# A change to a kernel

A Trainium2 kernel in Tile. Each change is traced through the code before it is run; then its result is given, and at the end why.

## The inputs

The reference program's inputs, by name, type and shape:

~~~text
x: float32 [4, 64, 256, 256]
L0_conv_c1_w: float32 [64, 64, 3, 3]
L0_conv_c1_b: float32 [64]
L0_conv_c2_w: float32 [128, 64]
L0_conv_c2_b: float32 [128]
L0_conv_sh_w: float32 [64, 1, 1, 3]
L0_conv_sh_b: float32 [64]
L0_conv_sv_w: float32 [64, 1, 3, 1]
L0_conv_sv_b: float32 [64]
L0_conv_gate_w: float32 [3, 64]
L0_conv_e0_w1: float32 [2, 64]
L0_conv_e0_b1: float32 [2]
L0_conv_e0_w2: float32 [2, 64]
L0_conv_e0_b2: float32 [2]
L0_conv_e0_w3: float32 [64, 2]
L0_conv_e0_b3: float32 [64]
L0_conv_e1_w1: float32 [4, 64]
L0_conv_e1_b1: float32 [4]
L0_conv_e1_w2: float32 [4, 64]
L0_conv_e1_b2: float32 [4]
L0_conv_e1_w3: float32 [64, 4]
L0_conv_e1_b3: float32 [64]
L0_conv_e2_w1: float32 [8, 64]
L0_conv_e2_b1: float32 [8]
L0_conv_e2_w2: float32 [8, 64]
L0_conv_e2_b2: float32 [8]
L0_conv_e2_w3: float32 [64, 8]
L0_conv_e2_b3: float32 [64]
L0_conv_proj_w: float32 [64, 64]
L0_conv_proj_b: float32 [64]
L1_conv_w1: float32 [64, 64, 3, 3]
L1_conv_b1: float32 [64]
L1_conv_gamma1: float32 [64]
L1_conv_beta1: float32 [64]
L1_conv_w2: float32 [64, 64, 3, 3]
L1_conv_b2: float32 [64]
L1_conv_gamma2: float32 [64]
L1_conv_beta2: float32 [64]
~~~

## The kernel

This version passes the check below. Lines that stand in the diff are not repeated here, as marked.

~~~python
# ... lines 1 to 5 stand in the diff
from concourse._compat import with_exitstack
F32 = mybir.dt.float32
F32R = mybir.dt.float32r
AF = mybir.ActivationFunctionType
ALU = mybir.AluOpType
AX = mybir.AxisListType
PSUM = bass.MemoryType.PSUM
DRAM = bass.MemoryType.DRAM
B, C, H, W = 4, 64, 256, 256
P = 128
NPAIR = H // 2
NSKEW = NPAIR + 1
PW = W + 2
# ... lines 19 to 24 stand in the diff
LOWS = (2, 4, 8)
NLOW = sum(LOWS)
GN_EPS = 1e-5
BN_EPS = 1e-5
KEEP = 14
QMAX = 127.0
ROUND = 12582912.0
# ... lines 32 to 38 stand in the diff
    stat = ctx.enter_context(tc.tile_pool(name="stat", bufs=2))
    ring = ctx.enter_context(tc.tile_pool(name="ring", bufs=3))
    psum = ctx.enter_context(tc.tile_pool(name="psum", bufs=1, space=PSUM))
    dram = ctx.enter_context(tc.tile_pool(name="dram", bufs=1, space=DRAM))
    BANKS = {"c": 2, "a": 2, "p": 1, "k": 1, "o": 2}
    def bank(tag, name):
# ... lines 45 to 56 stand in the diff
    def split_tiles(pool, name):
        tiles = [
            [pool.tile([P, CPAIR + 1, PW], F32R, name=f"half_{name}{i}{j}", bufs=1) for j in range(2)]
            for i in range(2)
        ]
        for t in (*tiles[0], *tiles[1]):
            nc.gpsimd.memset(t.bitcast(F32)[:, :, 0 : PW : PW - 1], 0.0)
        return tiles
    halves = split_tiles(layers.enter_context(tc.tile_pool(name="halves1", bufs=1)), "1")
    work = layers.enter_context(tc.tile_pool(name="work", bufs=2))
    def chunk_out(name, tag, bufs):
        return work.tile([P, CPAIR, W], F32, tag=tag, name=name, bufs=bufs)
    low = work.tile([P, NG // 4, GF], F32, name="low", bufs=1)
    plan = defaultdict(list)
    def at(step, order, call, *args):
        plan[step, order].append((call, args))
    eps = const.tile([P, 1], F32, name="eps")
    nc.vector.memset(eps, GN_EPS)
    eps_bn = const.tile([P, 1], F32, name="eps_bn")
    nc.vector.memset(eps_bn, BN_EPS)
    ones = const.tile([P, P], F32, name="ones")
    nc.vector.memset(ones, 1.0)
    zeros = const.tile([P, PW], F32, name="zeros")
    nc.vector.memset(zeros, 0.0)
    m128 = const.tile([P, io["m128"].shape[1]], F32, name="m128")
    def c128(name):
        return m128[:, col128[name][0] : col128[name][1]]
    def conv_weights(w):
# ... lines 85 to 95 stand in the diff
    wq = {n: const.tile([P, 6 * P], F32R, name=f"{n}_q") for n in ("w1", "w2")}
    w_scale = {n: column(f"scale_{n}") for n in ("w1", "w2")}
    sh = c128("sh")
    def weights():
        mset_t = chunk_out("mset", "o", 3)
        mset = flat(mset_t)[:, 0 : io["mset"].shape[1]]
        nc.sync.dma_start(mset, io["mset"])
        m64_t = chunk_out("m64", "o", 3)
        m64 = flat(m64_t)[0:C, 0 : io["m64"].shape[1]]
        nc.sync.dma_start(m64, io["m64"])
        def cset(name):
# ... lines 107 to 114 stand in the diff
        nc.vector.tensor_scalar(tap_bias, sv_sum, sh_bias, c128("sv_b"), ALU.mult, ALU.add)
        for i in range(2):
            nc.vector.tensor_scalar(end[:, i : i + 1], sh[:, 2 * i : 2 * i + 1], c128("c2_ba"), None, ALU.mult)
        nc.vector.tensor_scalar(ends, end, sv_sum, None, ALU.mult)
        nc.vector.tensor_scalar(outer, zeros[:, 0:W], sh_bias, None, ALU.add)
        nc.vector.tensor_tensor(outer[:, 0 : W : W - 1], outer[:, 0 : W : W - 1], end, ALU.subtract)
        nc.vector.tensor_scalar(outer, outer, c128("sv_outer"), None, ALU.mult)
# ... lines 122 to 129 stand in the diff
        ps = bank("o", "ps_pw3")
        nc.tensor.matmul(ps[:, 0, 0:C], c64("w3"), c64("proj_t")[:, 0:C], start=True, stop=True)
        nc.vector.tensor_copy(pw3, ps[:, 0, 0:C])
        ps = bank("o", "ps_pb3")
        nc.tensor.matmul(ps[:, 0, 0:3], c64("proj_t"), c64("b3"), start=True, stop=True)
        nc.vector.tensor_copy(pb3, ps[:, 0, 0:3])
        for name in ("w1", "w2"):
            w = cset(name)
            top = stat.tile([P, 1], F32, tag="s1", name=f"top_{name}")
            nc.vector.tensor_reduce(top, w, AX.X, ALU.max, apply_absolute_value=True)
            top_all = stat.tile([P, 1], F32, tag="s2", name=f"top_all_{name}")
            nc.gpsimd.partition_all_reduce(top_all, top, P, bass_isa.ReduceOp.max)
            scale = w_scale[name]
            nc.vector.tensor_scalar(scale, top_all, 1.0 / QMAX, None, ALU.mult)
            inv = stat.tile([P, 1], F32, tag="s3", name=f"inv_{name}")
            nc.vector.reciprocal(inv, scale)
            nc.vector.tensor_scalar(w, w, inv, ROUND, ALU.mult, ALU.add)
            nc.vector.tensor_scalar(w, w, ROUND, None, ALU.subtract)
            nc.vector.tensor_scalar(wq[name], w, QMAX, -QMAX, ALU.min, ALU.max)
    def combine(mv, n, avg, eps_t, out, name):
        mean = out[:, 0:1]
        ps = bank("k", f"ps_m_{name}")
        nc.tensor.matmul(ps[:, 0, 0:n], avg, mv[:, :, 0], start=True, stop=True)
        nc.vector.tensor_reduce(mean, ps[:, 0, 0:n], AX.X, ALU.add)
        nc.vector.tensor_scalar(mean, mean, 1.0 / n, None, ALU.mult)
        d = stat.tile([P, n], F32, tag="cd", name=f"d_{name}")
        nc.vector.tensor_scalar(d, mv[:, :, 0], mean, None, ALU.subtract)
        nc.vector.tensor_tensor(d, d, d, ALU.mult)
        nc.vector.tensor_tensor(d, d, mv[:, :, 1], ALU.add)
        ps = bank("p", f"ps_v_{name}")
        nc.tensor.matmul(ps[:, 0, 0:n], avg, d, start=True, stop=True)
        var = stat.tile([P, 1], F32, tag="cv", name=f"var_{name}")
        nc.vector.tensor_reduce(var, ps[:, 0, 0:n], AX.X, ALU.add)
        nc.scalar.activation(var, var, AF.Sqrt, bias=eps_t, scale=1.0 / n)
        nc.vector.reciprocal(out[:, 1:2], var)
    def group_norm(st, avg, out, name):
        mv = stat.tile([P, 1, 2], F32, tag="mv", name=f"mv_{name}")
        nc.vector.bn_aggr(mv[:, 0, :], flat(st))
        combine(mv, 1, avg, eps, out, name)
    def convolve(ps, w, tiles, i, n, matrices=(0, 1)):
        w = conv_weights(w)
        terms = [(kx, m, t) for m in matrices for kx in range(3) for t in tiles]
        for j, (kx, m, t) in enumerate(terms):
            nc.tensor.matmul(
                ps[:, 0:n, :],
                w[:, kx, m, :],
                t[:, i + m : i + m + n, kx : kx + W],
                start=(j == 0),
                stop=(j == len(terms) - 1),
            )
    def prepare(halves, y, k, a=0, e=CPAIR + 1):
        upper, lower = (t[:, a:e, 1 : 1 + W] for t in halves[k % 2])
        nc.scalar.activation(upper, y[:, a:e, :], AF.Copy)
        nc.vector.tensor_tensor(lower, y[:, a:e, :], upper.bitcast(F32), ALU.subtract)
    gn1, gn2, c1s, c1_bias = {}, {}, {}, {}
    bn1 = const.tile([P, B, 2], F32, name="bn1")
    bn2 = const.tile([P, B, 2], F32, name="bn2")
    st_x, x_in = {}, {}
    def stats_load(b, k, tag, bufs):
        x_in[b, k] = chunk_out(f"xs_in_{b}_{k}", tag, bufs)
        nc.sync.dma_start(flat(x_in[b, k]), x_s[b][:, k * CPAIR * W : (k + 1) * CPAIR * W])
    def stats_group(b, g):
        if g == 0:
            st_x[b] = stat.tile([P, NG, 6], F32, tag="st_x", name=f"st_x{b}")
        t = x_in[b, g // CG]
        i = g % CG * GP
        nc.vector.bn_stats(st_x[b][:, g, :], t[:, i : i + GP, :])
    def stats_end(b):
        own = stat.tile([P, 2], F32, tag="gx", name=f"gx_{b}")
        group_norm(st_x.pop(b), c128("avgx"), own, f"x{b}")
        gn1[b] = stat.tile([P, 2], F32, tag="gn1", name=f"gn1_{b}")
# ... lines 201 to 300 stand in the diff
            nc.tensor.matmul(
                flat(ps)[32 * q : 32 * q + 32], c128("e_w1"), xss.pop((b, 4 * j + q)), start=True, stop=True
            )
        nc.vector.scalar_tensor_tensor(low[:, j, :], flat(ps), c128("e_b1"), k_sb.pop((b, j)), ALU.add, ALU.mult)
    wm, out_bias, ys, st_y = {}, {}, {}, {}
    def gate(b):
        psum_t = stat.tile([P, 1], F32, tag="s1", name=f"psum_{b}")
        nc.vector.tensor_reduce(psum_t, pooled.pop(b), AX.X, ALU.add)
        spread = stat.tile([P, P], F32, tag="spread", name=f"spread_{b}", bufs=1)
        nc.vector.tensor_scalar(spread, ones, psum_t, 1.0 / (H * W), ALU.mult, ALU.mult)
        ps = bank("o", f"ps_g_{b}")
        nc.tensor.matmul(ps[:, 0, 0:3], spread, c128("gate"), start=True, stop=True)
        lg = stat.tile([P, 3], F32, tag="lg", name=f"lg_{b}")
        nc.vector.tensor_copy(lg, ps[:, 0, 0:3])
        mx = stat.tile([P, 1], F32, tag="s2", name=f"mx_{b}")
        nc.vector.tensor_reduce(mx, lg, AX.X, ALU.max)
        nc.vector.tensor_scalar(lg, lg, mx, None, ALU.subtract)
        g = stat.tile([P, 3], F32, tag="gate", name=f"gate_{b}")
        nc.scalar.activation(g, lg, AF.Exp)
        tot = stat.tile([P, 1], F32, tag="s3", name=f"tot_{b}")
        nc.vector.tensor_reduce(tot, g, AX.X, ALU.add)
        nc.vector.reciprocal(tot, tot)
        nc.vector.tensor_scalar(g, g, tot, None, ALU.mult)
        keep = stat.tile([P, 3], F32, tag="keep", name=f"keep_{b}")
        beat = stat.tile([P, 2], F32, tag="beat", name=f"beat_{b}")
        for e in range(3):
            for n, o in enumerate(j for j in range(3) if j != e):
                nc.vector.tensor_tensor(
                    beat[:, n : n + 1], g[:, o : o + 1], g[:, e : e + 1], ALU.is_ge if o < e else ALU.is_gt
                )
            nc.vector.tensor_tensor(keep[:, e : e + 1], beat[:, 0:1], beat[:, 1:2], ALU.mult)
        nc.vector.tensor_scalar(keep, keep, -1.0, 1.0, ALU.mult, ALU.add)
        nc.vector.tensor_tensor(g, g, keep, ALU.mult)
        wm[b] = stat.tile([P, 2, C], F32, tag="wm", name=f"wm_{b}")
        for par in range(2):
            pick = stat.tile([P, 3], F32, tag="pick", name=f"pick_{b}_{par}")
            nc.vector.tensor_tensor(pick, g, c128(f"of_{par}"), ALU.mult)
            row = stat.tile([P, 1], F32, tag="row", name=f"row_{b}_{par}")
            nc.vector.tensor_reduce(row, pick, AX.X, ALU.add)
            nc.vector.tensor_scalar(wm[b][:, par, :], pw3, row, None, ALU.mult)
        pick = stat.tile([P, 3], F32, tag="pick", name=f"pick_{b}_b")
        nc.vector.tensor_tensor(pick, g, pb3, ALU.mult)
        out_bias[b] = stat.tile([P, 1], F32, tag="ob", name=f"ob_{b}")
        nc.vector.tensor_reduce(out_bias[b], pick, AX.X, ALU.add)
        nc.vector.tensor_tensor(out_bias[b], out_bias[b], c128("proj_b"), ALU.add)
    def out_load(b, k):
        ys[b, k] = chunk_out(f"y_{b}_{k}", "o", 3)
        nc.sync.dma_start(ys[b, k], t1_d[b][:, k * CPAIR : (k + 1) * CPAIR, :])
    def out_groups(b, j):
        if j == 0:
            st_y[b] = stat.tile([P, NG, 6], F32, tag="st_y", name=f"st_y{b}", bufs=1)
        pss = []
        for g in (2 * j, 2 * j + 1):
            q = slice(32 * (g % 4), 32 * (g % 4) + 32)
            ps = bank("o", f"ps_o_{b}_{g}")
# ... lines 356 to 367 stand in the diff
        nc.vector.tensor_scalar(gn2[b][:, 2:3], gn2[b][:, 0:1], gn2[b][:, 1:2], -1.0, ALU.mult, ALU.mult)
    y_in, h_out, st_h = {}, {}, {}
    def conv1_load(b, k):
        y = y_in[b, k] = dense_in(f"yn_{b}_{k}", CPAIR + 1)
        a = 1 if k == 0 else 0
        nc.sync.dma_start(y[:, a : CPAIR + 1, :], y_d[b][:, k * CPAIR + a - 1 : (k + 1) * CPAIR, :])
    def conv1_prepare(b, k):
        y = y_in.pop((b, k))
        a = 1 if k == 0 else 0
        if k == 0:
            nc.gpsimd.memset(y[:, 0, :], 0.0)
        nc.scalar.activation(y[:, a:, :], y[:, a:, :], AF.Identity, bias=gn2[b][:, 2:3], scale=gn2[b][:, 1:2])
        prepare(halves, y, k)
    def conv1(b, s):
        if s == 0:
            st_h[b] = stat.tile([P, NG + 1, 6], F32, tag="st_h", name=f"st_h{b}")
        k, i = s // CG, s % CG * GP
        st = st_h[b]
        ps = bank("ca"[s % 2], f"ps_h_{b}_{s}")
        if s < NG:
            if i == 0:
                h_out[b] = chunk_out(f"h1_{b}_{k}", "s", 2)
            h = h_out[b][:, i : i + GP, :]
            convolve(ps, wq["w1"], halves[k % 2], i, GP)
            nc.scalar.activation(h, ps, AF.Identity, bias=c128("b1"), scale=w_scale["w1"])
            if s == 0:
                nc.vector.bn_stats(st[0:C, NG, :], h[0:C, 0, :])
                nc.vector.bn_stats(st[:, 0, :], h[:, 1, :])
            else:
                nc.vector.bn_stats(st[:, s, :], h)
            if s % CG == CG - 1:
                nc.scalar.dma_start(h1_d[b][:, k * CPAIR : (k + 1) * CPAIR, :], h_out.pop(b))
        else:
            h = stat.tile([P, 1, W], F32, tag="h_end", name=f"h_end_{b}")
            convolve(ps, wq["w1"], halves[(NCH - 1) % 2], CPAIR, 1, (0,))
            nc.scalar.activation(h, ps[:, 0:1, :], AF.Identity, bias=c128("b1"), scale=w_scale["w1"])
            nc.vector.bn_stats(st[C:P, NG, :], h[C:P, 0, :])
            nc.scalar.dma_start(h1_d[b][:, NPAIR:NSKEW, :], h)
            nc.vector.bn_aggr(bn1[:, b, :], flat(st_h.pop(b)))
    for k in range(NCH):
        stats_load(0, k, *(("s", 2), ("o", 3))[k % 2])
        if k == 0:
            nc.sync.dma_start(m128, io["m128"])
        for g in range(k * CG, (k + 1) * CG):
            stats_group(0, g)
    for k in range(2):
        front_load(0, k)
    weights()
# ... lines 416 to 461 stand in the diff
            call(*args)
    def bn_affine(mv, gamma, beta, out, name):
        ms = stat.tile([P, 2], F32, tag="ms", name=f"ms_{name}")
        combine(mv, B, c128("avg2"), eps_bn, ms, name)
        nc.vector.tensor_tensor(out[:, 0:1], ms[:, 1:2], c128(gamma), ALU.mult)
        t = stat.tile([P, 1], F32, tag="s1", name=f"t_{name}")
        nc.vector.tensor_tensor(t, ms[:, 0:1], out[:, 0:1], ALU.mult)
        nc.vector.tensor_tensor(out[:, 1:2], c128(beta), t, ALU.subtract)
    h_in = {}
    chunks = [(b, k) for b in range(B) for k in range(NCH)]
    def conv2_load(i):
        b, k = chunks[i]
        h = h_in[i] = dense_in(f"h_{b}_{k}", CPAIR + 1)
        nc.sync.dma_start(h, h1_d[b][:, k * CPAIR : (k + 1) * CPAIR + 1, :])
    def conv2_prepare(i):
        b, k = chunks[i]
        h = h_in.pop(i)
        cuts = (0, GP + 1, CPAIR + 1) if i == 0 else (0, CPAIR + 1)
        for a, e in zip(cuts, cuts[1:]):
            nc.scalar.activation(h[:, a:e, :], h[:, a:e, :], AF.Relu, bias=ss1[:, 1:2], scale=ss1[:, 0:1])
            if k == 0 and a == 0:
                nc.gpsimd.memset(h[C:P, 0, :], 0.0)
            if k == NCH - 1:
                nc.gpsimd.memset(h[0:C, CPAIR, :], 0.0)
            prepare(halves2, h, k, a, e)
    for i in range(2):
        conv2_load(i)
    ss1 = const.tile([P, 2], F32, name="ss1")
    bn_affine(bn1, "g1", "be1", ss1, "bn1")
    layers.close()
    kept = ctx.enter_context(tc.tile_pool(name="kept", bufs=1, reuse_waits="tile"))
    halves_pool = ExitStack()
    halves2 = split_tiles(
        halves_pool.enter_context(tc.tile_pool(name="halves2", bufs=1, reuse_waits="tile")), "2"
    )
    conv2_prepare(0)
    h2 = {}
    def chunk_h2(b, k):
        h2[b, k] = kept.tile([P, CPAIR, W], F32, tag="h2", name=f"h2_{b}_{k}", bufs=KEEP)
        return h2[b, k]
    for i, (b, k) in enumerate(chunks):
        if k == 0:
            st = stat.tile([P, NG, 6], F32, tag="st_h", name=f"st_h2_{b}")
        h = chunk_h2(b, k)
        for n in range(CG):
            if n == 0 and i + 2 < len(chunks):
                conv2_load(i + 2)
            if n == 0 and i + 1 < len(chunks):
                conv2_prepare(i + 1)
            ps = bank("ca"[n % 2], f"ps_h2_{b}_{k}_{n}")
            convolve(ps, wq["w2"], halves2[k % 2], n * GP, GP)
            o = h[:, n * GP : (n + 1) * GP, :]
            nc.scalar.activation(o, ps, AF.Identity, bias=c128("b2"), scale=w_scale["w2"])
            nc.vector.bn_stats(st[:, k * CG + n, :], o)
        if i < len(chunks) - KEEP:
            nc.scalar.dma_start(h2_d[b][:, k * CPAIR : (k + 1) * CPAIR, :], h)
            del h2[b, k]
        if k == NCH - 1:
            nc.vector.bn_aggr(bn2[:, b, :], flat(st))
    steps = chunks[-KEEP:] + chunks[:-KEEP]
    shift = const.tile([P, B], F32, name="shift")
    ss2 = const.tile([P, 2], F32, name="ss2")
    y_of = {}
    halves_pool.close()
    end = ctx.enter_context(tc.tile_pool(name="end", bufs=2, reuse_waits="tile"))
    AHEAD = 4
    def end_load(i):
        b, k = steps[i]
        if i % 5 < 3:
            y_of[i] = dense_in(f"y_end_{b}_{k}", CPAIR)
        else:
            y_of[i] = end.tile([P, CPAIR, W], F32, tag="y", name=f"y_end_{b}_{k}")
        nc.sync.dma_start(y_of[i], y_d[b][:, k * CPAIR : (k + 1) * CPAIR, :])
    for i in range(AHEAD):
        end_load(i)
    bn_affine(bn2, "g2", "be2", ss2, "bn2")
    for b in range(B):
        nc.vector.tensor_scalar(shift[:, b : b + 1], gn2[b][:, 2:3], ss2[:, 1:2], None, ALU.add)
    for i, (b, k) in enumerate(steps):
        if i + AHEAD < len(steps):
            end_load(i + AHEAD)
        y, h = y_of.pop(i), h2.pop((b, k))
        v = end.tile([P, CPAIR, W], F32, tag="v", name=f"v_{b}_{k}")
        nc.scalar.activation(v, y, AF.Identity, bias=shift[:, b : b + 1], scale=gn2[b][:, 1:2])
        nc.vector.scalar_tensor_tensor(h, h, ss2[:, 0:1], v, ALU.mult, ALU.add)
        nc.vector.scalar_tensor_tensor(h, h, 0.0, y, ALU.max, ALU.add)
        for par in range(2):
            nc.sync.dma_start(out_v[b, par][:, k * CPAIR : (k + 1) * CPAIR, :], h[par * C : (par + 1) * C])
        j = i - 3 + KEEP
        if i >= 3 and j < len(steps):
            b2, k2 = steps[j]
            nc.sync.dma_start(chunk_h2(b2, k2), h2_d[b2][:, k2 * CPAIR : (k2 + 1) * CPAIR, :])
def _packed(parts, rows):
    import numpy as np
    at, cols, n = {}, [], 0
    for name, a in parts.items():
        a = np.asarray(a).reshape(rows, -1)
        at[name] = (n, n + a.shape[1])
        cols.append(a)
        n += a.shape[1]
    return np.ascontiguousarray(np.concatenate(cols, axis=1)), at
def _layout(a):
    import numpy as np
    f = np.float32
    def pair(t, taps):
        z = np.zeros_like(t[..., 0, :])
        return np.concatenate(
            [np.stack([z if k is None else t[..., k, :] for k in outs], -2) for outs in taps]
        )
    N = None
    TO_SKEWED = (((N, 0), (0, 1)), ((1, 2), (2, N)))
    TO_ALIGNED = (((1, 0), (0, N)), ((N, 2), (2, 1)))
    def conv(w, how):
        t = w.transpose(1, 3, 2, 0)
        return np.stack([pair(t, taps) for taps in how], 2)
    def twice(v):
        return np.concatenate([v, v])
    def diagonal(m):
        z = np.zeros_like(m)
        return np.concatenate([np.concatenate([m, z], 1), np.concatenate([z, m], 1)])
    def rank_rows(v):
        v = np.concatenate([v, np.zeros((16 - NLOW, v.shape[1]), f)])
        return np.tile(v, (8, 1))
    e = [{k: np.asarray(a[f"L0_conv_e{i}_{k}"]) for k in ("w1", "b1", "w2", "b2", "w3", "b3")} for i in range(3)]
    l0 = {k[8:]: np.asarray(v) for k, v in a.items() if k.startswith("L0_conv_")}
    l1 = {k[8:]: np.asarray(v) for k, v in a.items() if k.startswith("L1_conv_")}
    w1, w2 = (np.concatenate([x[k] for x in e]) for k in ("w1", "w2"))
    w3 = np.concatenate([x["w3"] for x in e], axis=1)
    low_b1, low_b2 = (np.concatenate([x[k] for x in e])[:, None] for k in ("b1", "b2"))
    sv = l0["sv_w"].reshape(C, 3)
    c2_a = l0["c2_w"][:C].T
    expert = np.repeat(np.arange(3), LOWS)
    of = np.zeros((2, 4, 2, 16, 3), f)
    for par in range(2):
# ... lines 596 to 602 stand in the diff
        "avg2": (chan[:, None] == chan[None]).astype(f) / 2,
        "avgx": (np.arange(P)[:, None] // 4 == np.arange(P)[None] // 4).astype(f) / 4,
        "from_x": (np.arange(P)[:, None] == 2 * chan[None]).astype(f),
        "gate": twice(l0["gate_w"].T),
        "of_0": of[0], "of_1": of[1],
        "sh": twice(l0["sh_w"].reshape(C, 3)),
        "sv": twice(sv), "sv_outer": np.concatenate([sv[:, 0], sv[:, 2]]),
        "e_b1": rank_rows(low_b1), "e_b2": rank_rows(low_b2),
        "c1_b": twice(l0["c1_b"]), "c2_ba": twice(l0["c2_b"][:C]), "sh_b": twice(l0["sh_b"]),
        "sv_b": twice(l0["sv_b"]), "proj_b": twice(l0["proj_b"]),
        "b1": twice(l1["b1"]), "g1": twice(l1["gamma1"]), "be1": twice(l1["beta1"]),
        "b2": twice(l1["b2"]), "g2": twice(l1["gamma2"]), "be2": twice(l1["beta2"]),
# ... lines 615 to 622 stand in the diff
        "c2_bk": l0["c2_b"][C:],
        "w2_t": rank_rows(w2).T,
        "w3": rank_rows(w3.T).T,
        "proj_t": np.tile(l0["proj_w"].T, (1, 2)),
        "b3": np.stack([x["b3"] for x in e], 1),
    }
    return _packed(m128, P), _packed(mset, P), _packed(m64, C)
def kernel(**inputs):
    import numpy as _np
    import concourse.bacc as _bacc
    from concourse.bass_utils import run_bass_kernel_spmd as _run
    (m128, col128), (mset, colset), (m64, col64) = _layout(inputs)
    arrays = {"x": _np.ascontiguousarray(inputs["x"]), "m128": m128, "mset": mset, "m64": m64}
    nc = _bacc.Bacc("TRN2", target_bir_lowering=False, num_devices=1, dynamic_dma_scratch_size=1024)
    io = {n: nc.dram_tensor(f"in_{n}", a.shape, F32, kind="ExternalInput").ap() for n, a in arrays.items()}
    io["out"] = nc.dram_tensor("out_0", (B, C, H, W), F32, kind="ExternalOutput").ap()
    with tile.TileContext(nc) as tc:
        conv_preact_kernel(tc, io, col128, colset, col64)
    r = _run(nc, [{f"in_{n}": a for n, a in arrays.items()}], core_ids=[0])
    return r.results[0]["out_0"]
~~~

## The check

Each version is built for the chip and then run in the instruction-level simulator with its race detector on. The run must end, and the outputs must be finite and agree with the reference within bounds. A version can fail by a data race, a semaphore race, a deadlock, NaN or inf, wrong values, a read of memory that it has not written, or a refusal by the build. The simulator fills memory that was never written with NaN and refuses most reads of bytes that still belong to an earlier tile. Tile gives a tile its slot at its first write; tiles of one tag take their slots in the order in which the code first writes them, while other ready work may be reordered; a deadlock over slots is found when the kernel is built. The race detector takes semaphore waits and drains, with what follows from them, as order. Queue order serves between TensorE's matmuls and transposes, except in the row-tile case below; on another engine it does not order a compute instruction's write after an earlier compute instruction's read, whatever the distance. It also counts as data races, when nothing orders them, two engines on one PSUM bank and 32-partition quadrant, reads included; two matmuls from different row tiles of one tiling mode into one bank and quadrant; and two Pool instructions in which different Q7 cores both read or both write the same 16 partitions, the cores being counted from each operand's start partition. A wait on an engine's compute instruction covers its earlier compute instructions. Most reads of SBUF or PSUM bytes last written under another tensor's name are refused, padding included.

## Change 1, to the kernel above

~~~diff
--- before.py
+++ after.py
@@ -1,5 +1,6 @@
 from collections import defaultdict
 from contextlib import ExitStack
+from itertools import zip_longest
 import concourse.bass as bass
 import concourse.tile as tile
 from concourse import bass_isa, mybir
@@ -19,6 +20,7 @@
 GP = 2
 GF = GP * W
 NG = NPAIR // GP
+NOCT = NG // 2
 CG = 4
 CPAIR = CG * GP
 NCH = NG // CG
@@ -32,7 +34,6 @@
 @with_exitstack
 def conv_preact_kernel(ctx: ExitStack, tc: tile.TileContext, io, col128, colset, col64):
     nc = tc.nc
-    x_v = io["x"].rearrange("b c (r two) w -> b two c r w", two=2)
     x_s = io["x"].rearrange("b c (two r) w -> b (c two) (r w)", two=2)
     out_v = io["out"].rearrange("b c (r two) w -> b two c r w", two=2)
     const = ctx.enter_context(tc.tile_pool(name="const", bufs=1))
@@ -45,12 +46,13 @@
         return psum.tile([P, GP, W], F32, tag=tag, name=name, bufs=BANKS[tag])
     t1_d = [dram.tile([P, NPAIR, W], F32, name=f"t1_d{b}") for b in range(B)]
     y_d = [dram.tile([P, NPAIR, W], F32, name=f"y_d{b}") for b in range(B)]
+    y_v = [t.rearrange("(slot c) (q half) w -> half slot c q w", slot=2, half=2) for t in y_d]
     h1_d = [dram.tile([P, NSKEW, W], F32, name=f"h1_d{b}") for b in range(B)]
     h2_d = [dram.tile([P, NPAIR, W], F32, name=f"h2_d{b}") for b in range(B)]
     def flat(t):
         return t.rearrange("p a b -> p (a b)")
     def chunk_in(name):
-        return ring.tile([P, CPAIR + 1, PW], F32, tag="in", name=name)
+        return ring.tile([P, CPAIR + 2, PW], F32, tag="in", name=name)
     def dense_in(name, n):
         return flat(chunk_in(name))[:, 0 : n * W].rearrange("p (a b) -> p a b", b=W)
     layers = ExitStack()
@@ -85,11 +87,12 @@
         return w.rearrange("p (k m o) -> p k m o", k=3, m=2)
     def column(name, n=1):
         return const.tile([P, n], F32, name=name)
-    av = const.tile([P, 2, P], F32, name="av")
+    av = const.tile([P, 3, C], F32, name="av")
     sv_sum, sh_sum, sh_bias, tap_bias = (column(n) for n in ("sv_sum", "sh_sum", "sh_bias", "tap_bias"))
     end, ends = column("end", 2), column("ends", 2)
     outer = const.tile([P, W], F32, name="outer")
-    wk = const.tile([P, 2, 32], F32, name="wk")
+    wk = const.tile([P, 2, 2, 32], F32, name="wk")
+    both = const.tile([P, P], F32, name="both")
     k_bias = column("k_bias")
     pw3 = const.tile([P, C], F32, name="pw3")
     pb3 = column("pb3", 3)
@@ -107,8 +110,7 @@
             return mset[:, colset[name][0] : colset[name][1]]
         def c64(name):
             return m64[:, col64[name][0] : col64[name][1]]
-        for m in range(2):
-            nc.vector.tensor_tensor(av[:, m, :], cset(f"c2_a{m}"), cset(f"sv_{m}"), ALU.mult)
+        nc.vector.tensor_tensor(flat(av), cset("c2_a"), cset("sv"), ALU.mult)
         nc.vector.tensor_reduce(sv_sum, c128("sv"), AX.X, ALU.add)
         nc.vector.tensor_reduce(sh_sum, sh, AX.X, ALU.add)
         nc.vector.tensor_scalar(sh_bias, sh_sum, c128("c2_ba"), c128("sh_b"), ALU.mult, ALU.add)
@@ -122,8 +124,11 @@
         nc.vector.memset(wk, 0.0)
         ps = bank("k", "ps_wk")
         nc.tensor.matmul(ps[:, 0, 0:NLOW], c64("c2_k"), c64("w2_t")[:, 0:NLOW], start=True, stop=True)
-        nc.vector.tensor_copy(wk[0:C, 0, 0:NLOW], ps[0:C, 0, 0:NLOW])
-        nc.vector.tensor_copy(wk[C:P, 1, 16 : 16 + NLOW], ps[C:P, 0, 0:NLOW])
+        for s in range(2):
+            half = slice(s * C, s * C + C)
+            for i in range(2):
+                nc.vector.tensor_copy(wk[half, s, i, 16 * i : 16 * i + NLOW], ps[half, 0, 0:NLOW])
+        nc.vector.memset(both, 0.0)
         ps = bank("p", "ps_kb")
         nc.tensor.matmul(ps[:, 0, 0:1], c64("w2_t"), c64("c2_bk"), start=True, stop=True)
         nc.vector.tensor_tensor(k_bias, ps[:, 0, 0:1], c128("e_b2"), ALU.add)
@@ -201,100 +206,179 @@
         ps = bank("k", f"ps_gx_{b}")
         nc.tensor.matmul(ps[:, 0, 0:2], c128("from_x"), own, start=True, stop=True)
         nc.vector.tensor_copy(gn1[b], ps[:, 0, 0:2])
-        c1s[b] = stat.tile([P, 6 * P], F32, tag="c1s", name=f"c1s_{b}")
-        nc.vector.tensor_scalar(c1s[b], c128("c1"), gn1[b][:, 1:2], None, ALU.mult)
+        c1s[b] = stat.tile([P, 3, 3, C], F32, tag="c1s", name=f"c1s_{b}")
+        nc.vector.tensor_scalar(
+            c1s[b].rearrange("p a b c -> p (a b c)"), c128("c1"), gn1[b][:, 1:2], None, ALU.mult
+        )
+        for half in (slice(0, C), slice(C, P)):
+            nc.vector.tensor_reduce(both[half, half], c1s[b][half].rearrange("p a b c -> p c (a b)"), AX.X, ALU.add)
         ps = bank("p", f"ps_cb_{b}")
-        for i in range(6):
-            nc.tensor.matmul(
-                ps[:, 0, 0:1], c1s[b][:, i * P : (i + 1) * P], gn1[b][:, 0:1], start=(i == 0), stop=(i == 5)
-            )
+        nc.tensor.matmul(ps[:, 0, 0:1], both, gn1[b][:, 0:1], start=True, stop=True)
         c1_bias[b] = stat.tile([P, 1], F32, tag="c1b", name=f"c1b_{b}")
         nc.vector.tensor_tensor(c1_bias[b], c128("c1_b"), ps[:, 0, 0:1], ALU.subtract)
-    xs_of, hs, xss, k_sb, pooled = {}, {}, {}, {}, {}
+    xs_of, hs, xss, k_sb, pooled, open_c, open_a = {}, {}, {}, {}, {}, {}, {}
+    queued = mybir.DependencyInfo(mybir.DependencyClass.NoSync, mybir.DependencyReason.DATA)
+    finished = mybir.DependencyInfo(mybir.DependencyClass.Sync, mybir.DependencyReason.DATA)
+    before, phase, between = [], [], []
+    def depend(ins, others, how):
+        for i in others:
+            tc.add_manual_dep(ins.ins, i.ins.name, how, reason="bank change")
+    def divide(ins):
+        depend(ins, phase, queued)
+        if phase:
+            before[:] = phase
+            phase.clear()
+        between[:] = [ins]
+    def quarter(ps, out_half, in_half, w, rhs, at_out, **flags):
+        o, i = (slice(h * C, h * C + C) for h in (out_half, in_half))
+        ins = nc.tensor.matmul(ps[o, at_out[0] : at_out[1], :], w[i], rhs[i], **flags)
+        if phase:
+            depend(ins, phase[:1], queued)
+        else:
+            depend(ins, between, queued)
+            depend(ins, before, finished)
+        phase.append(ins)
+    def rounds(*lists):
+        for calls in zip_longest(*lists):
+            for call in calls:
+                if call:
+                    quarter(*call[0], **call[1])
     def front_load(b, k):
         x = xs_of[b, k] = chunk_in(f"x_{b}_{k}")
-        a = 1 if k == 0 else 0
-        for par in range(2):
+        for half, slot, first in ((0, 1, 0), (0, 2, 1), (1, 0, -1), (1, 1, 2)):
+            row, last = 2 * k * CPAIR + first, min(2 * (k + 1) * CPAIR, H - 1)
+            if row < 0:
+                row, slot = row + 4, slot + 2
+            n = (last - row) // 4 + 1
+            if slot == 0 or (half, slot) == (0, 1) or n > CG:
+                n = min(n, CG + 1)
+            else:
+                n = min(n, CG)
             nc.sync.dma_start(
-                x[par * C : (par + 1) * C, a : CPAIR + 1, 1 : 1 + W],
-                x_v[b, par][:, k * CPAIR + a - 1 : (k + 1) * CPAIR, :],
+                x[half * C : half * C + C, slot : slot + 2 * n - 1 : 2, 1 : 1 + W],
+                io["x"][b][:, row : row + 4 * n - 3 : 4, :],
             )
     def front_pad(b, k):
         x, mean = xs_of[b, k], gn1[b][:, 0:1]
-        edges = zeros[:, 0 : 2 * CPAIR + 2].rearrange("p (a b) -> p a b", b=2)
+        edges = zeros[:, 0 : 2 * CPAIR + 4].rearrange("p (a b) -> p a b", b=2)
         nc.gpsimd.tensor_scalar(x[:, :, 0 : PW : PW - 1], edges, mean, None, ALU.add)
         if k == 0:
-            nc.gpsimd.tensor_scalar(x[:, 0, :], zeros, mean, None, ALU.add)
+            nc.gpsimd.tensor_scalar(x[C:P, 0, :], zeros[C:P], mean[C:P], None, ALU.add)
         if k == NCH - 1:
-            last = xs_of[b, "end"] = stat.tile([P, 1, PW], F32, tag="x_end", name=f"x_end_{b}")
-            nc.gpsimd.tensor_scalar(last[:, 0, :], zeros, mean, None, ALU.add)
-    def front_conv(b, s):
-        if s == 0:
+            nc.gpsimd.tensor_scalar(x[0:C, CPAIR + 1, :], zeros[0:C], mean[0:C], None, ALU.add)
+    def conv_tile(b, n, t, in_half, first, last):
+        ps, x = open_c[n, t], xs_of[b, n // 2]
+        base = 4 * (n % 2) + 1
+        if in_half == t:
+            terms = ([(1, base), (2, base + 1)], [(0, base), (1, base + 1)])
+        elif t == 0:
+            terms = ([(0, base - 1)], [(2, base)])
+        else:
+            terms = ([(0, base + 1)], [(2, base + 2)])
+        lists = []
+        for out_half in range(2):
+            calls = [(ky, kx, slot) for ky, slot in terms[out_half] for kx in range(3)]
+            lists.append(
+                [
+                    (
+                        (ps, out_half, in_half, c1s[b][:, ky, kx, :], x[:, slot : slot + 3 : 2, kx : kx + W], (0, GP)),
+                        dict(start=(first and i == 0), stop=(last and i == len(calls) - 1)),
+                    )
+                    for i, (ky, kx, slot) in enumerate(calls)
+                ]
+            )
+        return lists
+    def front_conv_a(b, n):
+        if n == 0:
             pooled[b] = stat.tile([P, NG], F32, tag="pooled", name=f"pooled_{b}")
-        ps = bank("c", f"ps_c_{b}_{s}")
-        if s < NG:
-            n = GP
-            convolve(ps, c1s[b], (xs_of[b, s // CG],), s % CG * GP, n)
-        else:
-            n = 1
-            w = conv_weights(c1s[b])
-            last = (xs_of[b, NCH - 1][:, CPAIR : CPAIR + 1, :], xs_of.pop((b, "end")))
-            for i, (kx, m) in enumerate((kx, m) for kx in range(3) for m in range(2)):
-                nc.tensor.matmul(ps[:, 0:1, :], w[:, kx, m, :], last[m][:, :, kx : kx + W], start=(i == 0), stop=(i == 5))
-        h = hs[b, s] = work.tile([P, GP, W], F32, tag="h", name=f"h_{b}_{s}", bufs=6)
-        nc.scalar.activation(flat(h[:, 0:n, :]), flat(ps[:, 0:n, :]), AF.Gelu, bias=c1_bias[b])
-        if s == 0:
-            nc.gpsimd.memset(h[C:P, 0, :], 0.0)
-        if s == NG:
-            nc.gpsimd.memset(h[0:C, 0, :], 0.0)
-    def front_taps(b, g):
-        ps = bank("a", f"ps_a_{b}_{g}")
-        h, after = hs[b, g], hs[b, g + 1]
-        nc.tensor.matmul(flat(ps), av[:, 0, :], flat(h), start=True, stop=False)
-        nc.tensor.matmul(ps[:, 0, :], av[:, 1, :], h[:, 1, :], start=False, stop=False)
-        nc.tensor.matmul(ps[:, 1, :], av[:, 1, :], after[:, 0, :], start=False, stop=True)
-        t = work.tile([P, GP, W], F32, tag="t", name=f"t_{b}_{g}")
-        nc.scalar.activation(flat(t), flat(ps), AF.Identity, bias=tap_bias, scale=sh[:, 1:2])
-        nc.vector.scalar_tensor_tensor(
-            t[:, :, 1:W], ps[:, :, 0 : W - 1], sh[:, 0:1], t[:, :, 1:W], ALU.mult, ALU.add
-        )
-        nc.vector.scalar_tensor_tensor(
-            t[:, :, 0 : W - 1], ps[:, :, 1:W], sh[:, 2:3], t[:, :, 0 : W - 1], ALU.mult, ALU.add
-        )
-        nc.vector.tensor_tensor(
-            t[:, :, 0 : W : W - 1],
-            t[:, :, 0 : W : W - 1],
-            ends.unsqueeze(1).to_broadcast([P, GP, 2]),
-            ALU.subtract,
-        )
-        if g == 0:
-            nc.vector.tensor_tensor(t[0:C, 0, :], t[0:C, 0, :], outer[0:C], ALU.subtract)
-        if g == NG - 1:
-            nc.vector.tensor_tensor(t[C:P, 1, :], t[C:P, 1, :], outer[C:P], ALU.subtract)
-        xss[b, g] = work.tile([P, GF], F32, tag="xs", name=f"xs_{b}_{g}", bufs=5)
-        nc.scalar.activation(xss[b, g], flat(t), AF.Gelu, accum_out=pooled[b][:, g : g + 1])
+        for t in range(2):
+            open_c[n, t] = bank("c", f"ps_c_{b}_{n}_{t}")
+        rounds(*conv_tile(b, n, 0, 0, True, False), *conv_tile(b, n, 1, 1, True, False))
+    def front_conv_b(b, n):
+        rounds(*conv_tile(b, n, 1, 0, False, True), *conv_tile(b, n, 0, 1, False, True))
+        for t in range(2):
+            h = hs[b, n, t] = work.tile([P, GP, W], F32, tag=f"h{t}", name=f"h_{b}_{n}_{t}", bufs=5)
+            nc.scalar.activation(flat(h), flat(open_c.pop((n, t))), AF.Gelu, bias=c1_bias[b])
+    def taps_lists(b, n, slot, in_half, first, last):
+        ps = open_a[n, slot]
+        own = [(hs[b, n, t], (0, GP), 0) for t in range(2)]
+        above = [(hs[b, n - 1, 1], (0, 1), 1)] if n > 0 else []
+        above += [(hs[b, n, 1], (1, 2), 0)]
+        below = [(hs[b, n, 0], (0, 1), 1)]
+        below += [(hs[b, n + 1, 0], (1, 2), 0)] if n < NOCT - 1 else []
+        terms = {
+            (0, 0): ([(1, [own[0]])], [(1, [own[1]])]),
+            (0, 1): ([(2, [own[0]]), (0, above)], [(0, [own[0]]), (2, [own[1]])]),
+            (1, 0): ([(0, [own[0]]), (2, [own[1]])], [(0, [own[1]]), (2, below)]),
+            (1, 1): ([(1, [own[0]])], [(1, [own[1]])]),
+        }[slot, in_half]
+        lists = []
+        for out_half in range(2):
+            calls = [(tap, *piece) for tap, pieces in terms[out_half] for piece in pieces]
+            lists.append(
+                [
+                    (
+                        (ps, out_half, in_half, av[:, tap, :], h[:, q : q + to[1] - to[0], :], to),
+                        dict(start=(first and i == 0), stop=(last and i == len(calls) - 1)),
+                    )
+                    for i, (tap, h, to, q) in enumerate(calls)
+                ]
+            )
+        return lists
+    def front_taps_a(b, n):
+        for slot in range(2):
+            open_a[n, slot] = bank("a", f"ps_a_{b}_{n}_{slot}")
+        rounds(*taps_lists(b, n, 1, 0, True, False), *taps_lists(b, n, 0, 1, True, False))
+    def front_taps_b(b, n):
+        rounds(*taps_lists(b, n, 0, 0, False, True), *taps_lists(b, n, 1, 1, False, True))
+        for slot in range(2):
+            ps = open_a.pop((n, slot))
+            t = work.tile([P, GP, W], F32, tag="t", name=f"t_{b}_{n}_{slot}")
+            nc.scalar.activation(flat(t), flat(ps), AF.Identity, bias=tap_bias, scale=sh[:, 1:2])
+            nc.vector.scalar_tensor_tensor(
+                t[:, :, 1:W], ps[:, :, 0 : W - 1], sh[:, 0:1], t[:, :, 1:W], ALU.mult, ALU.add
+            )
+            nc.vector.scalar_tensor_tensor(
+                t[:, :, 0 : W - 1], ps[:, :, 1:W], sh[:, 2:3], t[:, :, 0 : W - 1], ALU.mult, ALU.add
+            )
+            nc.vector.tensor_tensor(
+                t[:, :, 0 : W : W - 1],
+                t[:, :, 0 : W : W - 1],
+                ends.unsqueeze(1).to_broadcast([P, GP, 2]),
+                ALU.subtract,
+            )
+            if n == 0 and slot == 0:
+                nc.vector.tensor_tensor(t[0:C, 0, :], t[0:C, 0, :], outer[0:C], ALU.subtract)
+            if n == NOCT - 1 and slot == 1:
+                nc.vector.tensor_tensor(t[C:P, 1, :], t[C:P, 1, :], outer[C:P], ALU.subtract)
+            g = 2 * n + slot
+            xss[b, g] = work.tile([P, GF], F32, tag="xs", name=f"xs_{b}_{g}", bufs=6)
+            nc.scalar.activation(xss[b, g], flat(t), AF.Gelu, accum_out=pooled[b][:, g : g + 1])
     def front_k(b, j):
         ps = bank("k", f"ps_k_{b}_{j}")
-        for i, (m, o) in enumerate(((0, 0), (1, 0), (1, 1))):
+        for t in range(2):
             for q in range(4):
-                out = ps[32 * q : 32 * q + 32]
-                if i == 0:
-                    out, rhs = flat(out), flat(hs[b, 4 * j + q])
-                else:
-                    out, rhs = out[:, o, :], hs[b, 4 * j + q + o][:, 1 - o, :]
-                nc.tensor.matmul(out, wk[:, m, :], rhs, start=(i == 0), stop=(i == 2))
-        for q in range(4):
-            hs.pop((b, 4 * j + q))
+                nc.tensor.matmul(
+                    flat(ps)[32 * q : 32 * q + 32],
+                    wk[:, q % 2, t, :],
+                    flat(hs[b, 2 * j + q // 2, t]),
+                    start=(t == 0),
+                    stop=(t == 1),
+                )
         k_sb[b, j] = work.tile([P, GF], F32, tag="k", name=f"k_{b}_{j}")
         nc.scalar.activation(k_sb[b, j], flat(ps), AF.Identity, bias=k_bias)
-    def front_proj(b, g):
+    def front_proj(b, n, slot):
+        g = 2 * n + slot
         ps = bank("p", f"ps_p_{b}_{g}")
-        nc.tensor.matmul(flat(ps), c128("proj"), xss[b, g], start=True, stop=True)
-        k, i = g // CG, g % CG * GP + 1
-        t1 = xs_of[b, k][:, i : i + GP, 1 : 1 + W]
+        divide(nc.tensor.matmul(flat(ps), c128("proj"), xss[b, g], start=True, stop=True))
+        k, i = n // 2, 4 * (n % 2) + 1 + slot
+        t1 = xs_of[b, k][:, i : i + 3 : 2, 1 : 1 + W]
         nc.vector.tensor_tensor(t1, ps, t1, ALU.add)
         if g % CG == CG - 1:
             nc.sync.dma_start(t1_d[b][:, k * CPAIR : (k + 1) * CPAIR, :], xs_of[b, k][:, 1 : CPAIR + 1, 1 : 1 + W])
+    def front_divide(b, n):
+        ps = bank("p", f"ps_n_{b}_{n}")
+        divide(nc.tensor.matmul(ps[:, 0, 0:1], ones, ones[:, 0:1], start=True, stop=True))
     def front_q(b, j):
         ps = bank("k", f"ps_q_{b}_{j}")
         for q in range(4):
@@ -356,12 +440,18 @@
             nc.tensor.matmul(flat(ps), flat(wm[b])[q], low[q, g // 4, :], start=True, stop=True)
             pss.append(ps)
         for g, ps in zip((2 * j, 2 * j + 1), pss):
-            k, i = g // CG, g % CG * GP
-            y = ys[b, k][:, i : i + GP, :]
+            k, i = g // CG, g % CG // 2 * 4 + g % 2
+            y = ys[b, k][:, i : i + 3 : 2, :]
             nc.vector.scalar_tensor_tensor(y, ps, out_bias[b], y, ALU.add, ALU.add)
             nc.vector.bn_stats(st_y[b][:, g, :], y)
             if g % CG == CG - 1:
-                nc.sync.dma_start(y_d[b][:, k * CPAIR : (k + 1) * CPAIR, :], ys.pop((b, k)))
+                y = ys.pop((b, k))
+                for half in range(2):
+                    for slot in range(2):
+                        nc.sync.dma_start(
+                            y_v[b][half, slot][:, k * CG : (k + 1) * CG],
+                            y[half * C : half * C + C, slot : CPAIR - 1 + slot : 2],
+                        )
     def out_end(b):
         gn2[b] = const.tile([P, 3], F32, name=f"gn2_{b}")
         group_norm(st_y.pop(b), c128("avg4"), gn2[b][:, 0:2], f"y{b}")
@@ -416,46 +506,53 @@
     stats_end(0)
     for k in range(2):
         front_pad(0, k)
-    F_STEPS = NG + 1
+    F_STEPS = NOCT
+    CONV1 = B * F_STEPS
     def plan_front(b):
         t = b * F_STEPS
         for k in range(NCH):
             if b > 0 or k >= 2:
-                at(t + 4 * k - 5, 0, front_load, b, k)
-                at(t + 4 * k - 4, 1, front_pad, b, k)
-        for s in range(NG + 1):
-            at(t + s, 2, front_conv, b, s)
-        for g in range(NG):
-            at(t + g + 2, 4, front_taps, b, g)
-            at(t + g + 3, 6, front_proj, b, g)
+                at(t + 2 * k - 1, 0, front_load, b, k)
+                at(t + 2 * k - 1, 1, front_pad, b, k)
+        for n in range(NOCT):
+            at(t + n, 2, front_conv_a, b, n)
+            at(t + n, 5, front_conv_b, b, n)
+            at(t + n + 2, 6, front_taps_a, b, n)
+            at(t + n + 2, 9, front_taps_b, b, n)
+            at(t + n + 3, 3, front_proj, b, n, 0)
+            at(t + n + 3, 7, front_proj, b, n, 1)
         for j in range(NG // 4):
-            at(t + 4 * j + 5, 5, front_k, b, j)
-            at(t + 4 * j + 6, 7, front_q, b, j)
-        at(t + NG + 3, 5, gate, b)
+            at(t + 2 * j + 3, 4, front_k, b, j)
+            at(t + 2 * j + 4, 8, front_q, b, j)
+        if b == 0:
+            for n in range(3):
+                at(n, 3, front_divide, b, n)
+                at(n, 7, front_divide, b, n)
+        at(t + NOCT + 2, 1, gate, b)
     def plan_stats(b, t, per):
         for k in range(NCH):
             at(t + int((k - 1) * CG / per), 0, stats_load, b, k, "s", 2)
         for g in range(NG):
-            at(t + int(g / per), 9, stats_group, b, g)
-        at(t + int(NG / per) + 1, 9, stats_end, b)
-    def plan_out(b, t, per):
+            at(t + int(g / per), 10, stats_group, b, g)
+        at(t + int(NG / per) + 1, 10, stats_end, b)
+    def plan_out(b, t, per, order):
         for k in range(NCH):
             at(t + int((k - 1.5) * 2 / per) - 1, 0, out_load, b, k)
         for j in range(NG // 2):
-            at(t + int(j / per), 3, out_groups, b, j)
-        at(t + int(NG / 2 / per) + 1, 9, out_end, b)
+            at(t + int(j / per), order, out_groups, b, j)
+        at(t + int(NG / 2 / per) + 1, 10, out_end, b)
     def plan_conv1(b):
-        t = B * F_STEPS + b * (NG + 1)
+        t = CONV1 + b * (NG + 1)
         for k in range(NCH):
-            at(t + 4 * k - (6 if k < 3 else 9), 0, conv1_load, b, k)
-            at(t + 4 * k - 4, 1, conv1_prepare, b, k)
+            at(CONV1 - 1 + 2 * k if b == 0 and k < 3 else t + 4 * k - 9, 0, conv1_load, b, k)
+            at(CONV1 - 1 + 2 * k + k % 2 if b == 0 and k < 3 else t + 4 * k - 4, 1, conv1_prepare, b, k)
         for s in range(NG + 1):
             at(t + s, 2, conv1, b, s)
     for b in range(B):
         plan_front(b)
         if b < B - 1:
-            plan_stats(b + 1, b * F_STEPS + 2, 1.15)
-        plan_out(b, (b + 1) * F_STEPS + 5, 0.64 if b < B - 1 else 0.25)
+            plan_stats(b + 1, b * F_STEPS + 2, 2.35)
+        plan_out(b, (b + 1) * F_STEPS + 3, 1.25 if b < B - 1 else 0.25, 4)
         plan_conv1(b)
     for key in sorted(plan):
         for call, args in plan[key]:
@@ -596,7 +693,7 @@
         of[par, :, par, np.arange(NLOW), expert] = 1.0
     chan = np.arange(P) % C
     m128 = {
-        "c1": conv(l0["c1_w"], TO_SKEWED),
+        "c1": twice(l0["c1_w"].transpose(1, 2, 3, 0)),
         "e_w1": diagonal(np.concatenate([w1.T, np.zeros((C, 16 - NLOW), f)], 1)),
         "proj": diagonal(l0["proj_w"].T),
         "avg4": (chan[:, None] // 2 == chan[None] // 2).astype(f) / 4,
@@ -615,8 +712,7 @@
     }
     mset = {
         "w1": conv(l1["w1"], TO_SKEWED), "w2": conv(l1["w2"], TO_ALIGNED),
-        **{f"c2_a{m}": pair(np.stack([c2_a] * 3, 1), taps) for m, taps in enumerate(TO_ALIGNED)},
-        **{f"sv_{m}": pair(np.stack([sv.T] * C), taps) for m, taps in enumerate(TO_ALIGNED)},
+        "c2_a": twice(np.stack([c2_a] * 3, 1)), "sv": twice(np.stack([sv.T] * C)),
     }
     m64 = {
         "c2_k": np.tile(l0["c2_w"][C:], (1, 2)),
~~~

### Trace

1. Hunks in order.
- Import `zip_longest`; `NOCT = NG // 2` = 32 (NG 64, CPAIR 8, NCH 16).
- `x_v` removed; `y_v` added, a DRAM view of `y_d`; tag "in" grows to [128, 10, 258].
- `av` becomes [P,3,C], `wk` [P,2,2,32]; new `both` [P,P].
- `weights()`: one multiply for `av`, four copies into `wk`, memset of `both`.
- `stats_end`: `c1s` [P,3,3,C], two reduces into `both`, one matmul on "p".
- `depend`, `divide`, `quarter`, `rounds`: 64×64 matmuls with manual edges.
- `front_load`/`front_pad`: new row layout.
- Conv and taps split into a/b phases on tags "c" and "a"; `h0`, `h1` bufs=5; `xs` bufs=6.
- `front_k`, `front_proj`, new `front_divide` ("k", "p").
- `out_groups`: strided `y`, four stores through `y_v`.
- Plan: new steps, and new orders for some calls.
- Host: `c1`, `c2_a`, `sv`.

2. Loads, with R = 16k.
- (0,1,0): n = 16//4+1 = 5, slots 1,3,5,7,9, rows R..R+16.
- (0,2,1): n=4, slots 2..8, rows R+1...
- (1,0,-1): n = 17//4+1 = 5, slots 0..8, rows R-1..R+15.
- (1,1,2): n=4, slots 1..7, rows R+2...
- k=0: row -1 becomes row 3, slot 2, n=4. Slot 0 of half 1 is filled by `x[C:P, 0, :]`.
- k=15: last=255, (0,1,0) gives n=4, and slot 9 of half 0 is padded.

Half 0 slot 0 and half 1 slot 9 stay unwritten. In `conv_tile`, `base - 1` occurs for t=0, in_half=1, so only half 1 reads slot 0. `base + 2` occurs for in_half=0: 7 and 9. No unwritten slot is read.

3. Conv values, with r = R+4q. Half 0 holds r at base and r+1 at base+1. Half 1 holds r-1, r+2, r+3 at base-1, base, base+1.
- Tile 0: out 0 = row r (ky1·r, ky2·(r+1), ky0·(r-1)); out 1 = row r+1 (ky0·r, ky1·(r+1), ky2·(r+2)).
- Tile 1: out 0 = row r+2, out 1 = row r+3, with r+4 at base+2 of half 0.

All three taps are correct. `both` is block-diagonal, memset in `weights()` before `stats_end(0)`, and gives the sum over nine taps times the mean.

4. Taps. Slot 0 yields rows r and r+2; slot 1 yields r+1 and r+3, the layout of x at base and base+1 that `front_proj` adds. Row r takes tap0 from `above`, `hs[n-1,1]` q=1 half 1 = row r-1. Each `front_taps_a` list opens with a full (0,2) matmul carrying `start`, and out halves lie in different quadrants, so no group clears another's bits. `wk[half s, s, i]` sends row r+2t+s to partitions 16t of quadrant q, matching the diagonal `e_w1` over slot q%2. `y_v` puts row r+2·half+slot at channel block `slot`, pair 2Q+half: consistent.

5. Do different row tiles meet unordered in one bank? The Trainium skill, "PSUM — Partial Sum Buffer", says software must synchronise row tiles writing one bank. Per step the TensorE order is conv_a(2), divide(3), conv_b(5), taps_a(6), divide(7), taps_b(9), and taps_b shares a phase with the next conv_a. Phases are therefore {taps_b, conv_a} and {conv_b, taps_a}. Within a phase each bank has one row tile: conv_a c0←half 0, c1←half 1; conv_b the reverse.

The first quarter of a phase runs `depend(ins, before, finished)`, and the rest queue behind `phase[:1]`. Step 0: conv_a, `front_divide`, conv_b waits on conv_a. Steps 0–2 use `front_divide`; from step 3 `front_proj` (t+n+3) divides, covering t+3..t+34, so image changes are covered. At the end, taps_a(31) and taps_b(31) run at t+33 around proj(30,1) at order 7. The edges hold; reuse of a slot waits on the ScalarE and VectorE readers.

6. Slots of `h0`/`h1`, bufs=5. `hs[n,t]` is written at t+n order 5. Its last readers:
- `hs[n,1]` as `above` in taps_b(n+1), step n+3, order 9.
- `front_k(j)` at 2j+3, reading 2j and 2j+1.

At step n+4 order 5, tiles n+1..n+4 are live: four, five at most. At step s, `h1` holds s-3..s. Five suffices. `front_k(j)` at 2j+3 follows the write of 2j+1.

7. `xs`, bufs=6: g=2n,2n+1 are written at n+2 order 9. `front_q(j)` at 2j+4 order 8 reads 4j..4j+3, the last written at 2j+3. Before it four are live; step 2j+4 order 9 comes after. Fits.

8. Tag "in", ring bufs=3. `x[k]` loads at t+2k-1. Its last use is proj(n=2k+1, slot 1) at t+2k+4 order 7, then the `t1_d` store. `x[k+3]` loads at t+2k+5 order 0, after that store in code order. Three slots suffice, across images too (x[b+1,0] at t+31 is k=16).

9. The handover to conv1, CONV1=128, b=3 with t=96. x13 is freed at 126, x14 at 128 order 7, x15 at 130 order 7.
- `conv1_load` k=0 at 127 takes x13's slot.
- k=1 at 129 takes a free slot, `yn0`'s or x14's.
- Prepare k=0 at 127 frees `yn0`; prepare k=1 at 130; k=2 loads at 131.
- k=3 loads at 128+12-9 = 131, also order 0, after k=2.

At 131, `yn1` (prepared at 130) and x15 are free, `yn0` too. k=2 prepares at 131, k=3 at 136, k=4 loads at 135. Live count stays at most three.

10. `halves[k % 2]` is a persistent tile with no ring. For b=0, prepare runs at `CONV1 - 1 + 2 * k + k % 2`: k=0 at 127, k=1 at 130, k=2 at 127+4+0 = 131, order 1. conv1(0,s) runs at 128+s, order 2, with k = s//4. Chunk 0 is convolved at steps 128, 129, 130, 131. Prepare k=2 at (131, 1) writes `halves[0]` before conv1(0,3) at (131, 2) reads it.

Is this only the general pattern? The other branch, `t + 4 * k - 4`, gives k=2 at t+4, after chunk 0's last step t+3: safe there. The new branch lands one step earlier. Code order defines the dependency, so s=3 reads after the write, fully ordered, and convolves chunk 2's rows 4 × 8 pairs away, precisely slots 6..8 of `halves[0]` now holding chunk 2. `h1` pairs 6–7 of image 0 come out finite and wrong, across all channels, four rows; the `bn1` statistics shift slightly. No race and no NaN.

11. Remaining plan checks.
- `gate(b)` at t+34 order 1 follows the last `pooled` write at t+33 order 9.
- For images 0 to 2, `out_load(k)` at T+35+int(1.6k-2.4)-1: k=15 far after its store at T+34; k=0 at T+32.
- `low[j]` overwritten by the next image at T+36+2j; read by out_groups 2j, 2j+1 at T+35+int((2j+1)/1.25) ≤ T+36+2j, order 4 before 8. j=0: 35. Safe.
- `stats_end(b+1)` at t+30 precedes `front_pad` at t+31.
- Stats tag "s", bufs=2: loads at t+2+int(1.7(k-1)); chunk k-2's last group at int((4k-5)/2.35) may trail in the same step (k=2: load +1, group 3 at +1). The load waits on VectorE work that needs only earlier loads, so there is no cycle.
- The SBUF total is not formed here.

12. Weighing. Layout, accumulation flags and row-tile edges close. The overwrite of `halves[0]` at step 131 before conv1(0,3) holds on every schedule. A row-tile race or lack of SBUF is possible but not shown by the printed lines. The forecast is a completed run with wrong rows in image 0.

Verdict before the run: it gives wrong values (chance of passing: 6 in 100).

### Result

The version failed with a data race.

~~~text
PsumBankConflict: PSUM bank conflict (core 0): PE WRITE(ps_c_0_0_1_322) and the earlier PE WRITE(ps_c_0_0_1_322) both use PSUM bank 5, partitions 0-31, and nothing orders them: the earlier instruction is PE instruction #31 and engine PE is only synchronized with PE instructions through #13. PSUM collision: two Tensor Engine matmuls from different row tiles (stationary operands at SBUF partitions 64 and 0, tiling mode 64x64) write the same PSUM bank quadrant (partitions 0-63 and 0-63) without ordering. The PE array runs different row tiles of one tiling mode concurrently; on trn2 this is NRT error 1004 (PSUM_COLLISION) at 4 or more fp32 columns per matmul and silently wrong sums at 1-2 columns.
Prior Instruction I-345 :  PE Matmult out=[dt.float32@ps_c_0_0_1_322_set:[[512, 64], [1, 512]]] in=[dt.float32@x_0_0_226_set+165638:[[2580, 64], [516, 2], [1, 256]], dt.float32@c1s_0_309_set+37376:[[576, 64], [1, 64]]] start_tensor_calc=False stop_tensor_calc=False tile_size=(64, 64) tile_position=(64, 0) 
Current Instruction I-349 :  PE Matmult out=[dt.float32@ps_c_0_0_1_322_set:[[512, 64], [1, 512]]] in=[dt.float32@x_0_0_226_set+516:[[2580, 64], [516, 2], [1, 256]], dt.float32@c1s_0_309_set:[[576, 64], [1, 64]]] start_tensor_calc=False stop_tensor_calc=False tile_size=(64, 64) tile_position=(0, 0) 
~~~

## Trying a fix

The message names `ps_c_0_0_1`, last written in `conv_a` from SBUF partition 64 (PE #31) and then by the first quarter of `conv_b` from partition 0. That quarter carries the edges `depend(ins, before, finished)` to all 24 matmuls of `conv_a`, yet PE is synchronized only through #13. So a `Sync` edge from TensorE to TensorE gave no wait; #13 likely comes from the slot of `ps_n`. The change's line `depend(ins, before, finished)` is at fault. A repair needs a wait through another engine: a VectorE read of the dividing matmul, then a `Sync` edge from that read to the next phase. `front_proj` has such a read; `front_divide` needs one. Trace step 10 found a second fault, the early prepare of chunk 2, mended in the plan.

~~~diff
--- before.py
+++ after.py
@@ -220,14 +220,12 @@
     queued = mybir.DependencyInfo(mybir.DependencyClass.NoSync, mybir.DependencyReason.DATA)
     finished = mybir.DependencyInfo(mybir.DependencyClass.Sync, mybir.DependencyReason.DATA)
-    before, phase, between = [], [], []
+    phase, between = [], []
     def depend(ins, others, how):
         for i in others:
             tc.add_manual_dep(ins.ins, i.ins.name, how, reason="bank change")
-    def divide(ins):
+    def divide(ins, read):
         depend(ins, phase, queued)
-        if phase:
-            before[:] = phase
-            phase.clear()
-        between[:] = [ins]
+        phase.clear()
+        between[:] = [read]
     def quarter(ps, out_half, in_half, w, rhs, at_out, **flags):
         o, i = (slice(h * C, h * C + C) for h in (out_half, in_half))
@@ -236,6 +234,5 @@
             depend(ins, phase[:1], queued)
         else:
-            depend(ins, between, queued)
-            depend(ins, before, finished)
+            depend(ins, between, finished)
         phase.append(ins)
     def rounds(*lists):
@@ -371,13 +368,15 @@
         g = 2 * n + slot
         ps = bank("p", f"ps_p_{b}_{g}")
-        divide(nc.tensor.matmul(flat(ps), c128("proj"), xss[b, g], start=True, stop=True))
+        mm = nc.tensor.matmul(flat(ps), c128("proj"), xss[b, g], start=True, stop=True)
         k, i = n // 2, 4 * (n % 2) + 1 + slot
         t1 = xs_of[b, k][:, i : i + 3 : 2, 1 : 1 + W]
-        nc.vector.tensor_tensor(t1, ps, t1, ALU.add)
+        divide(mm, nc.vector.tensor_tensor(t1, ps, t1, ALU.add))
         if g % CG == CG - 1:
             nc.sync.dma_start(t1_d[b][:, k * CPAIR : (k + 1) * CPAIR, :], xs_of[b, k][:, 1 : CPAIR + 1, 1 : 1 + W])
     def front_divide(b, n):
         ps = bank("p", f"ps_n_{b}_{n}")
-        divide(nc.tensor.matmul(ps[:, 0, 0:1], ones, ones[:, 0:1], start=True, stop=True))
+        mm = nc.tensor.matmul(ps[:, 0, 0:1], ones, ones[:, 0:1], start=True, stop=True)
+        seen = stat.tile([P, 1], F32, tag="s1", name=f"seen_{b}_{n}")
+        divide(mm, nc.vector.tensor_copy(seen, ps[:, 0, 0:1]))
     def front_q(b, j):
         ps = bank("k", f"ps_q_{b}_{j}")
@@ -546,5 +545,5 @@
         for k in range(NCH):
             at(CONV1 - 1 + 2 * k if b == 0 and k < 3 else t + 4 * k - 9, 0, conv1_load, b, k)
-            at(CONV1 - 1 + 2 * k + k % 2 if b == 0 and k < 3 else t + 4 * k - 4, 1, conv1_prepare, b, k)
+            at(CONV1 - 1 + 2 * k + k % 2 if b == 0 and k < 2 else t + 4 * k - 4, 1, conv1_prepare, b, k)
         for s in range(NG + 1):
             at(t + s, 2, conv1, b, s)
~~~

The dividing matmul is queued behind its whole phase, VectorE waits for it, and the next phase's first quarter waits for VectorE; the other quarters queue behind that one. All new edges point backward in code order, so a cycle is unlikely, and `seen` reuses tag `s1`, adding no space. Chunk 2 is now prepared at step 132, after `conv1(0, 3)` at 131. The remaining risk is a fault past step 0 that the early stop hid. Chance of passing: 77 in 100.

The patched version passed the check.

The run confirms that a wait through VectorE orders the row tiles; the patched version was not run on a chip. The patch cures the fault and keeps the split phases. Each phase's first quarter now also waits for VectorE's read, and `front_divide` gains six small copies in all. The try's "A repair needs a wait through another engine" is too strict: the check also takes a drain as order, so this route is one repair and not the only one. No run tested moving the prepare of chunk 2 alone, and the origin of #13 stays a guess.

## Why change 1 failed

The check's rule decides: queue order does not serve between matmuls from different row tiles of one tiling mode into one bank and quadrant, and only a wait or drain, with what follows from them, does. Before the change, `convolve` and `front_taps` used all 128 stationary partitions, so these banks never saw two row tiles. The Trainium skill, "TensorE: Matmul & The Clock Gate", states that matmuls complete in program order, so one wait on the dividing matmul covers the phase queued before it.

The Trainium skill, "PSUM — Partial Sum Buffer", leaves this synchronization to software (on a chip: not run).

The second fault has its own rule: code order fixes which data a read of a reused tile gets. A prepare that overwrites `halves[0]` must come after the last `conv1` step that reads the old chunk.

The trace in hindsight. Step 5 asked the right question and closed it wrongly: "The edges hold" assumed that a Sync edge always yields a semaphore wait. The printed code shows that `before` held only `nc.tensor.matmul` results and that `divide` received a matmul, so no other engine stood in between. Step 12's "row-tile edges close" inherits the error. That such an edge yields no wait is shown by the run, not by the printed lines. The conflict falls in step 0 of the plan, far ahead of step 131.

Step 6 misplaces one reader: `above` is used only by `taps_lists(b, n, 0, 1, True, False)`, so `hs[n,1]` is read as `above` in taps_a(n+1) at order 6, not in taps_b at order 9; five slots still suffice.

The second fault of step 10 follows from the code (its wrong values: not run). The patched version lacks it: `conv1_prepare` for k=2 moves to `t + 4 * k - 4` = 132. One number there is false: chunk 2 lies 2 × 8 = 16 pairs from chunk 0, not "4 × 8".

To carry over. When a change makes two row tiles of one tiling mode write one PSUM bank and quadrant in turn, name the semaphore wait or the drain that stands between them. A manual Sync edge with TensorE matmuls at both ends gave no such wait here, while a route through another engine's instruction did.
